# A change to a kernel

A Trainium2 kernel in raw Bass. Each change is traced through the code before it is run; then its result is given, and at the end why.

## The inputs

From the reference program:

~~~python
kernel_name = 'mk_xattn_ffn_d2_seqx_r4_22eaa5'
~~~

The reference program's inputs, by name, type and shape:

~~~text
x: float32 [4, 1024, 256]
ctx_1024: float32 [4, 77, 256]
mask_1x1xSxS2_fk1: float32 [1, 1, 1024, 77]
mask_Bx1xSxS2_bk1: bool [4, 1, 1024, 77]
L0_xattn_wq_w: float32 [256, 256]
L0_xattn_wq_b: float32 [256]
L0_xattn_wk_w: float32 [256, 256]
L0_xattn_wk_b: float32 [256]
L0_xattn_wv_w: float32 [256, 256]
L0_xattn_wv_b: float32 [256]
L0_xattn_wo_w: float32 [256, 256]
L0_xattn_wo_b: float32 [256]
L0_ffn_router: float32 [256, 8]
L0_ffn_experts_gate: float32 [8, 256, 128]
L0_ffn_experts_up: float32 [8, 256, 128]
L0_ffn_experts_down: float32 [8, 128, 256]
L0_ffn_shared_gate: float32 [256, 256]
L0_ffn_shared_up: float32 [256, 256]
L0_ffn_shared_down: float32 [256, 256]
L1_xattn_Wq: float32 [256, 256]
L1_xattn_bq: float32 [256]
L1_xattn_Wk: float32 [256, 256]
L1_xattn_bk: float32 [256]
L1_xattn_Wv: float32 [256, 256]
L1_xattn_bv: float32 [256]
L1_xattn_Wo: float32 [256, 256]
L1_xattn_bo: float32 [256]
L1_ffn_ln1_g: float32 [256]
L1_ffn_ln1_b: float32 [256]
L1_ffn_w1: float32 [1024, 256]
L1_ffn_b1: float32 [1024]
L1_ffn_ln2_g: float32 [1024]
L1_ffn_ln2_b: float32 [1024]
L1_ffn_w2: float32 [256, 1024]
L1_ffn_b2: float32 [256]
~~~

## The kernel

This version passes the check below. Parts that the changes do not touch are left out, as marked.

~~~python
from contextlib import ExitStack
import numpy as np
import concourse.bass as bass
from concourse import mybir
F32 = mybir.dt.float32
F32R = mybir.dt.float32r
BF16 = mybir.dt.bfloat16
U8 = mybir.dt.uint8
ALU = mybir.AluOpType
ACT = mybir.ActivationFunctionType
AX = mybir.AxisListType
P = 128
B, SQ, D = 4, 1024, 256
SK = 77
HEADS, DH = 16, 16
G = D // P
HG = HEADS // G
T = B * SQ // P
TB = SQ // P
CK = -(-HG * SK // P)
LASTK = HG * SK - (CK - 1) * P
QH = P // 4
PAIRS = HG // 2
ROWS_OF_HEADS = P // QH
HQ = HG // ROWS_OF_HEADS
NE, TOPK, DE, DS = 8, 2, 128, 256
CH = NE + DS // P
ST = 4
AHEAD = 2
ROWSETS, XSETS = 4, 3
NG = T // ST
GW = ST * P
ROW = D + 2 * NE
TURNS = 3
TOKENS = T * P
HALF = GW // 2
REGION = TOKENS + 2 * HALF
NH = TOPK * TOKENS // HALF + NE
NQ = NH // 2
WC = 2 * G * D + 2 * D
PIECE, RAW, SPLIT_FROM = 512, 4, 8
PIECES = CH + CH // 2
HID = 1024
KH = HID // P
QUAD = 4
# ... lines 46 to 51 stand in the diff
HUGE = 3e38
MAGIC = 1.5 * 2.0 ** 23
SCORE = DH ** -0.5
def piece(t, width):
    return bass.ds(t * width, width)
def hold(dve, sem, value, spare):
    dve.wait_ge(sem, value)
    dve.memset(spare, 0.0)
def count(eng, sem, n):
    if n > 0:
        eng.wait_ge(sem, n)
def lay_out_steps(step, lead, lag=0):
    for t in range(-lead, T + lag):
        step(t, t % 2, lambda k: 0 <= t + k < T)
def run_steps(eng, step, lead, lag=0):
    first, last = lag, T - lead
    some = lambda t: lambda k: 0 <= t + k < T
    for t in range(-lead, first):
        step(t, t % 2, some(t))
    pairs = (last - first) // 2
    with eng.Fori(0, pairs) as i:
        for u in range(2):
            step(2 * i + (first + u), (first + u) % 2, lambda k: True)
    for t in range(first + 2 * pairs, T + lag):
        step(t, t % 2, some(t))
def run_quads(step):
    lead, lag = 2, 1
    for q in range(-lead, NQ + lag):
        step(q, q // 2, q % 2, lambda k: 0 <= q + k < NQ)
def variance(dve, sb, tiles, v, s_v):
    dve.tensor_scalar(v, sb["mv"][:, tiles, 1], EPS, None, ALU.add).then_inc(s_v, 1)
def inverse_root(act, v, y, n, s_v, s_y):
    act.wait_ge(s_v, n + 1)
    act.activation(y, v, ACT.Ln).then_inc(s_y, 1)
    act.wait_ge(s_y, 2 * n + 1)
    act.activation(y, y, ACT.Exp, scale=-0.5).then_inc(s_y, 1)
def factors(dve, sb, tiles, v, y, n, s_y, s_f, to=("rs", "nm")):
    rs, nm = sb[to[0]][:, tiles], sb[to[1]][:, tiles]
    dve.wait_ge(s_y, 2 * n + 2)
    dve.tensor_tensor(rs, y, y, ALU.mult).then_inc(s_f, 1)
    dve.wait_ge(s_f, 5 * n + 1)
    dve.tensor_tensor(v, v, rs, ALU.mult).then_inc(s_f, 1)
    dve.wait_ge(s_f, 5 * n + 2)
    dve.tensor_scalar(v, v, -0.5, 1.5, ALU.mult, ALU.add).then_inc(s_f, 1)
    dve.wait_ge(s_f, 5 * n + 3)
    dve.tensor_tensor(rs, y, v, ALU.mult).then_inc(s_f, 1)
    dve.wait_ge(s_f, 5 * n + 4)
    dve.scalar_tensor_tensor(nm, sb["mv"][:, tiles, 0], -1.0, rs, ALU.mult, ALU.mult).then_inc(s_f, 1)
def open_norm(pool, sb, tiles, v, step, to):
    pool.tensor_scalar(v, sb["mv"][:, tiles, 1], EPS, None, ALU.add).then_inc(step, 1)
    pool.tensor_scalar(sb[to[1]][:, tiles], sb["mv"][:, tiles, 0], -1.0, None, ALU.mult).then_inc(step, 1)
def close_norm(pool, sb, tiles, v, powers, n, step, to):
    rs, nm = sb[to[0]][:, tiles], sb[to[1]][:, tiles]
    pool.wait_ge(step, 4 * n + 2)
    pool.tensor_tensor(rs, v, powers, ALU.pow).then_inc(step, 1)
    pool.wait_ge(step, 4 * n + 3)
    pool.tensor_tensor(nm, nm, rs, ALU.mult).then_inc(step, 1)
def keep_busy(pe, sb, bank, n):
    for _ in range(n):
        pe.matmul(bank[:, 0:P], sb["ident"][:], sb["ident"][:], start=True, stop=True, skip_group_check=True)
def norm_x(act, sb, t, done):
    act.activation(sb["ha"][:, t, :], sb["x"][:, t, :], ACT.Identity, scale=sb["rs_x"][:, t:t + 1],
                   bias=sb["nm_x"][:, t:t + 1]).then_inc(done, 1)
def offset_x(pool, sb, part):
    first, behind = OFFSETS[part:part + 2]
    own = sb["b2"][:].rearrange("p (a d) -> p a d", a=1).broadcast_to([P, behind - first, D])
    pool.dma_start(sb["x"][:, first:behind, :], own, accum_op=ALU.add).then_inc(sb["biased"][part], 16)
def scale_x(pool, sb, t, step):
    pool.tensor_tensor(sb["ha"][:, t, :], sb["ha"][:, t, :], sb["g1"][:], ALU.mult).then_inc(step, 1)
def shift_x(pool, sb, t, n, step):
    pool.wait_ge(step, n)
    pool.tensor_tensor(sb["ha"][:, t, :], sb["ha"][:, t, :], sb["c1"][:], ALU.add).then_inc(step, 1)
def largest_x(dve, sb, first, n, done):
    dve.tensor_reduce(sb["sa"][:, 0, first:first + n], sb["ha"][:, first:first + n, :], AX.X, ALU.max,
                      apply_absolute_value=True).then_inc(done, 1)
def unit_x(dve, sb, of, done):
    dve.tensor_scalar(sb["sa"][:, 1, of], sb["sa"][:, 0, of], sb["clip"][:, 0:1], 1.0 / 127.0, ALU.max,
                      ALU.mult).then_inc(done, 1)
def inverse_x(dve, sb, of, done):
    dve.reciprocal(sb["sa"][:, 2, of], sb["sa"][:, 1, of]).then_inc(done, 1)
def round_x(pool, sb, t, done):
    tile = sb["ha"][:, t, :]
    pool.tensor_scalar(tile, tile, sb["sa"][:, 2, t:t + 1], MAGIC, ALU.mult, ALU.add).then_inc(done, 1)
def diagonal(pool, sb, t, done):
    pool.tensor_scalar(sb["dg"][t % 2][:], sb["ident"][:], sb["sa"][:, 2, t:t + 1], 1.0, ALU.mult,
# ... lines 137 to 159 left out
def keys_phase(nc, dram, sb):
    with ExitStack() as ctx:
        sem = lambda n: taken(ctx, nc, sb, n + sb["tag"])
        sbt = lambda n, s, d=F32: ctx.enter_context(nc.sbuf_tensor(n + sb["tag"], s, d))
# ... lines 164 to 172 left out
        pst = lambda n, s: ctx.enter_context(nc.psum_tensor(n + sb["tag"], s, F32))
# ... lines 174 to 197 left out
        def _(pool):
# ... lines 199 to 201 left out
            pool.memset(sb["ident"][:], 0.0).then_inc(s_c, 1)
# ... lines 203 to 223 left out
            pool.affine_select(out=sb["ident"][:], in_=sb["ident"][:], compare_op=ALU.not_equal, fill=1.0,
# ... lines 225 to 237 left out
        def _(act):
# ... lines 239 to 246 left out
            for b in range(B):
# ... lines 248 to 250 left out
                act.activation(rep[b % 2][:, :, 0:HG * SK].rearrange("p g (a n) -> p g a n", n=SK),
                               c.broadcast_to([P, G, HG, SK]), ACT.Copy)
                act.activation(rep[b % 2][:, :, HG * SK:CK * P], sb["ctx"][:, :, 0:CK * P - HG * SK],
                               ACT.Copy).then_inc(s_rep, 1)
# ... lines 255 to 328 left out
def attention_phase(nc, dram, sb, layer):
    tag = sb["tag"]
    spent, sb["spent"] = sb["spent"] if layer else [], [] if layer else sb["spent"]
    with ExitStack() as ctx:
        sem = lambda n: taken(ctx, nc, sb, n + tag)
        sbt = lambda n, s, d=F32: ctx.enter_context(nc.sbuf_tensor(n + tag, s, d))
        pst = lambda n, s, d=F32: ctx.enter_context(nc.psum_tensor(n + tag, s, d))
# ... lines 336 to 367 left out
        if layer == 1:
# ... lines 369 to 373 left out
            halves = [slice(i * HID, (i + 1) * HID) for i in range(2)]
            yb = [sb["ha"][:, a * TB:(a + 1) * TB, :] for a in range(TOPK)]
            raw = [sb[n][:].rearrange("p k n -> p (k n)") for n in ("w1", "w2")]
            rounded = [sb[n][:].rearrange("p k n -> p (k n)") for n in ("q1", "q2")]
            ABS, TOTAL, ROWS = (4, 5, 6, 7), 8, (9, 11, 13, 15, 17, 19)
            SCALES, CLIPS, ROUNDS = (24, 25, 28, 29), (26, 27, 30, 31), (27, 28, 31, 32)
# ... lines 380 to 382 left out
        X, K, V, sel, MV = sb["x"], sb["K"], sb["V"], sb["sel"], sb["mv"]
# ... lines 384 to 438 left out
        def _(pool):
# ... lines 440 to 449 left out
            def bias(t):
                pool.wait_ge(normed, t + 1)
                pool.tensor_tensor(X[:, t, :], X[:, t, :], bo[:], ALU.add).then_inc(biased, 1)
# ... lines 453 to 456 left out
            def join(n, a):
# ... lines 458 to 462 left out
                pool.tensor_tensor(X[:, own, :], X[:, own, :], yb[a][:, 2 * n:2 * (n + 1), :], ALU.add).then_inc(joined, 1)
            def second_pair():
                own = X[:, AHEAD:ST, :]
# ... lines 466 to 468 left out
                for n in range(ST - AHEAD):
                    tile = X[:, AHEAD + n, :]
                    pool.tensor_tensor(tile, tile, sb["rep"][n][:, ST * D:(ST + 1) * D], ALU.add).then_inc(first_joined, 1)
            def second_half(a):
                of = X[:, ST:TB, :].rearrange("p t d -> p (t d)")
# ... lines 474 to 478 left out
            def rows_of(t):
                if t == ROWS[0]:
                    pool.wait_ge(sb["mlp_in"], 16 * len(MLP_ROWS))
                    pool.wait_ge(s_q, 2)
                    pool.tensor_scalar(sb["clip"][:], sb["wsi"][:], 1e-5, None, ALU.mult).then_inc(rows_ok, 1)
# ... lines 484 to 486 left out
                for n in range(4):
                    if t == ROWS[2 + n]:
                        row = sb[("g2", "c2")[n // 2]][:, n % 2 * 512:(n % 2 + 1) * 512]
# ... lines 490 to 534 left out
            def step(t, u, has):
# ... lines 536 to 540 left out
                if has(1):
                    bias(t + 1)
# ... lines 543 to 554 left out
        def _(pe):
            def turn_x(t, u):
                pe.wait_ge(normed, t + 1)
                count(pe, xt_sb, t)
                count(pe, pt_sb, J * (t - 3) + J - 2)
                for k in range(G):
                    mm = pe.transpose(spare_half(t)[:, k * P:(k + 1) * P], xn[u][:, k * P:(k + 1) * P], sb["ident"][:])
                mm.then_inc(xt_ps, 1)
            def queries(t, u):
                pe.wait_ge(xt_sb, t + 1)
                count(pe, masked, t)
# ... lines 566 to 571 left out
            def scores(t, u):
                pe.wait_ge(q_sb, t + 1)
                count(pe, masked, t)
# ... lines 575 to 580 left out
            def turn_p(t, u, j):
# ... lines 582 to 587 left out
                count(pe, pt_sb, J * t + j - 1)
                for n in of_chunks(j):
                    g, c = chunks[n]
                    mm = pe.transpose(pT[:, (J * t + j) % 2, (n % 4) * P:(n % 4 + 1) * P],
                                      pr[u][:, g, c * P:(c + 1) * P], sb["ident"][:])
                mm.then_inc(pt_ps, 1)
            def weigh(t, u):
                count(pe, o_norm, t)
# ... lines 596 to 608 left out
            def project(t, u):
                pe.wait_ge(o_norm, t + 1)
                count(pe, added, t)
# ... lines 612 to 615 left out
            def turn_first():
                pe.wait_ge(masked, T)
                for j in range(ST):
                    pe.wait_ge(first_normed, j + 1)
                    for k in range(G):
                        mm = pe.transpose(pS[:, j, k * P:(k + 1) * P], sb["sx"][0][:, j, k * P:(k + 1) * P], sb["ident"][:])
                    mm.then_inc(first_turned, 1)
            def head_turn():
                pe.wait_ge(masked, T)
                pe.wait_ge(x_round, 2)
                for n in range(2):
                    for k in range(G):
                        at = n * D + k * P
                        mm = pe.transpose(pS[:, 2, at:at + P], sb["ha"][:, n, k * P:(k + 1) * P], sb["ident"][:])
# ... lines 630 to 683 left out
        def _(act):
            if layer == 0:
                act.preload_act_table_set("natural_log_exp_and_others")
            def norm(t, u):
                count(act, factor_step, 4 * turned_by(t, own_norm))
                count(act, xt_ps, t - 1)
                act.activation(xn[u], X[:, t, :], ACT.Identity, scale=sb["rs"][:, t:t + 1],
                               bias=sb["nm"][:, t:t + 1]).then_inc(normed, 1)
            def xt_out(t, u):
                act.wait_ge(xt_ps, t + 1)
                count(act, q_ps, t - 1)
                act.activation(xt[u], spare_half(t), ACT.Copy).then_inc(xt_sb, 1)
            def q_out(t, u):
                act.wait_ge(q_ps, t + 1)
                count(act, scored, t - 1)
                for g in range(G):
                    last = act.activation(q[u][:, g * P:(g + 1) * P], asked(g), ACT.Identity,
                                          bias=bqkv[:, 0, g:g + 1])
                last.then_inc(q_sb, 1)
            def exp(t, u):
                act.wait_ge(shifted, t + 1)
                count(act, pt_ps, J * (t - 1))
                act.activation(pr[u][:, :, 0:NS].rearrange("p g (b n) -> p g b n", b=ROWS_OF_HEADS),
                               sm[u][:].rearrange("p (b g n) -> p g b n", b=ROWS_OF_HEADS, g=G), ACT.Exp).then_inc(exped, 1)
            def pt_out(t, u, j):
                if j == 0:
                    count(act, weighed, t - 1)
# ... lines 711 to 714 left out
                act.activation(pt[u][:, lo:lo + n, :].rearrange("p n t -> p (n t)"),
                               pT[:, (J * t + j) % 2, 0:n * P], ACT.Copy).then_inc(pt_sb, 1)
            def inverse(t, u):
# ... lines 718 to 720 left out
                act.activation(rc[u][:], rc[u][:], ACT.Exp, scale=-1.0).then_inc(recips, 1)
            def round_weights(n):
                act.wait_ge(sb["raw_in"][n % RAW], 16 * (n // RAW + 1))
                act.activation(weight_piece(sb, 0, n), raw_part(sb, n % RAW), ACT.Copy).then_inc(sb["split_high"], 1)
# ... lines 725 to 748 left out
            def norm_first(j):
                act.wait_ge(factor_step, 4 * turned_by(j, moe_norm))
                act.activation(sb["sx"][0][:, j, 0:D], X[:, j, :], ACT.Identity, scale=sb["rs"][:, j:j + 1],
                               bias=sb["nm"][:, j:j + 1]).then_inc(first_normed, 1)
            def high_first(j):
                act.wait_ge(first_turned, j + 1)
                act.activation(sb["xh_first"][opening(j)], turned_bank(j), ACT.Copy).then_inc(first_high, 1)
            def with_weights(t, u, has):
# ... lines 757 to 762 left out
                if layer == 1:
                    if t == T - 1:
                        act.wait_ge(head_turned, 1)
                        act.activation(sb["qat_first"][:].rearrange("p n k q -> p (n k q)"), pS[:, 2, :], ACT.Copy,
                                       bias=-MAGIC).then_inc(head_copied, 1)
                    if t in ABS:
                        n, half = ABS.index(t) // 2, halves[ABS.index(t) % 2]
                        act.wait_ge(sb["w_in"], 2 * 16)
                        act.activation(rounded[n][:, half], raw[n][:, half], ACT.Abs,
                                       accum_out=rowsum[:, ABS.index(t):ABS.index(t) + 1]).then_inc(s_abs, 1)
                    if t in ROUNDS:
                        n, half = ROUNDS.index(t) // 2, halves[ROUNDS.index(t) % 2]
                        act.wait_ge(s_clip, ROUNDS.index(t) + 1)
                        act.wait_ge(s_abs, len(ABS))
                        act.activation(rounded[n][:, half], raw[n][:, half], ACT.Copy, bias=-MAGIC).then_inc(w_rounded, 1)
# ... lines 778 to 781 left out
        def _(dve):
            def mask(t, u):
                dve.wait_ge(scored, t + 1)
                count(dve, exped, t - 1)
# ... lines 786 to 792 left out
            def largest(t, u):
                dve.wait_ge(masked, t + 1)
                dve.tensor_reduce(mx[u][:], sm[u][:].rearrange("p (h k) -> p h k", k=SK),
                                  AX.X, ALU.max).then_inc(maxed, 1)
# ... lines 797 to 802 left out
            def normalise(t, u):
                count(dve, projected, t - 1)
                dve.wait_ge(refined, 2 * t + 2)
                dve.scalar_tensor_tensor(ot[u][:], pO[:, 0:D], -1.0, rc[u][:], ALU.mult, ALU.mult).then_inc(o_norm, 1)
            def add(t):
                dve.wait_ge(projected, t + 1)
                dve.wait_ge(biased, t + 1)
                dve.tensor_tensor(X[:, t, :], pA[:, 0:D], X[:, t, :], ALU.add).then_inc(added, 1)
            def stats(t, u):
                dve.wait_ge(added, t + 1)
                dve.bn_stats(st[u][:], X[:, t, :]).then_inc(stated, 1)
# ... lines 814 to 821 left out
            def early_stats(t):
# ... lines 823 to 831 left out
                for n in ahead(t):
                    dve.bn_stats(early[:, n, :], X[:, n, :]).then_inc(early_st, 1)
# ... lines 834 to 837 left out
            def scales():
                dve.wait_ge(s_tot, 1)
                dve.tensor_reduce(wabs[:], pO[:, 0:4].rearrange("p (n h) -> p n h", h=2), AX.X, ALU.add).then_inc(s_q, 1)
                dve.wait_ge(s_q, 1)
                dve.tensor_scalar(sb["wsi"][:], wabs[:], 1.0 / (HID * D), 1e-5, ALU.mult, ALU.max).then_inc(s_q, 1)
                dve.wait_ge(s_q, 2)
                dve.reciprocal(wsc[:], sb["wsi"][:]).then_inc(s_q, 1)
            def quantise(t):
                if t in SCALES:
                    n, half = SCALES.index(t) // 2, halves[SCALES.index(t) % 2]
                    dve.wait_ge(s_q, 3)
                    dve.tensor_scalar(raw[n][:, half], raw[n][:, half], wsc[:, n:n + 1], 1.0, ALU.mult,
                                      ALU.min).then_inc(s_scaled, 1)
                if t in CLIPS:
                    n, half = CLIPS.index(t) // 2, halves[CLIPS.index(t) % 2]
                    dve.wait_ge(s_scaled, CLIPS.index(t) + 1)
                    dve.tensor_scalar(raw[n][:, half], raw[n][:, half], -1.0, MAGIC, ALU.max, ALU.add).then_inc(s_clip, 1)
# ... lines 855 to 915 left out
def moe_phase(nc, dram, sb):
    tag = sb["tag"]
    spent, sb["spent"] = sb["spent"], []
    with ExitStack() as ctx:
        sem = lambda n: taken(ctx, nc, sb, n + tag)
        sbt = lambda n, s, d=F32: ctx.enter_context(nc.sbuf_tensor(n + tag, s, d))
        pst = lambda n, s, d=F32: ctx.enter_context(nc.psum_tensor(n + tag, s, d))
# ... lines 923 to 990 left out
        X = sb["x"][:].rearrange("p t d -> p (t d)")
        f32 = lambda ap: ap.bitcast(F32)
        RS, NM = sb["rs"], sb["nm"]
# ... lines 994 to 1004 left out
        def _(sp):
# ... lines 1006 to 1021 left out
            for q in range(NQ):
# ... lines 1023 to 1025 left out
                for half in range(2):
                    n, to = 2 * q + half, sx[q % 2][:, half * (ST // 2):(half + 1) * (ST // 2), :]
# ... lines 1028 to 1063 left out
        def _(pe):
# ... lines 1065 to 1068 left out
            def turn(g, j):
# ... lines 1070 to 1072 left out
                for k in range(G):
                    mm = pe.transpose(pX[:, k * P:(k + 1) * P], rows[g % ROWSETS][:, j, k * P:(k + 1) * P], sb["ident"][:])
# ... lines 1075 to 1082 left out
            def route_back(g):
                pe.wait_ge(l_sb, g + 1)
                for j in range(ST):
                    mm = pe.transpose(pL[:, j * P:(j + 1) * P], lg[:, j * P:(j + 1) * P], sb["ident"][:])
# ... lines 1087 to 1113 left out
            def down(s, c):
                n = 2 * s + c
                pe.wait_ge(hl_ok, n + 3)
                if c == 0:
                    pe.wait_ge(added, s + 1)
                wh, wl = W[:, NE + c, 2 * G * D:2 * G * D + D], W[:, NE + c, 2 * G * D + D:WC]
                for j in range(ST):
                    h, l = hh[c][:, j * P:(j + 1) * P], hl[c][:, j * P:(j + 1) * P]
                    pe.matmul(pD[:, j, :], h, wh, start=(c == 0 and j % 2 == 0), stop=False, skip_group_check=True)
                    pe.matmul(pD[:, j, :], h, wl, start=False, stop=False, skip_group_check=True)
                    mm = pe.matmul(pD[:, j, :], l, wh, start=False, stop=(c == 1), skip_group_check=True)
                mm.then_inc(dn_ps, 1)
# ... lines 1126 to 1128 left out
            def group(s):
# ... lines 1130 to 1140 left out
                down(s, 0)
                turn_ahead(s, 3)
                down(s, 1)
# ... lines 1144 to 1163 left out
            down(0, 0)
            turn(2, 3)
            down(0, 1)
# ... lines 1167 to 1174 left out
            def quad_turn(q, h, u):
                pe.wait_ge(loaded[u], 32 * (h + 1))
                pe.wait_ge(q_low, 2 * q + 1)
                for k in range(G):
                    for j in range(ST):
                        mm = pe.transpose(bX[k][:, j * P:(j + 1) * P], sx[u][:, j, k * P:(k + 1) * P], sb["ident"][:])
                    mm.then_inc(q_turned, 1)
            def quad_gate_up(q, u):
# ... lines 1183 to 1185 left out
                for half in range(2):
                    own = slice(half * HALF, (half + 1) * HALF)
                    for a in range(2):
                        for k in range(G):
                            at = k * D + a * P
                            mm = three(pe, pGU[u][:, a, own], wb[u][:, half, at:at + P],
                                       wb[u][:, half, G * D + at:G * D + at + P],
# ... lines 1193 to 1244 left out
        def _(act):
# ... lines 1246 to 1249 left out
            def norm(g, j):
# ... lines 1251 to 1254 left out
                act.activation(rows[g % ROWSETS][:, j, 0:D], X[:, piece(t, D)], ACT.Identity, scale=RS[:, bass.ds(t, 1)],
                               bias=NM[:, bass.ds(t, 1)]).then_inc(normed, 1)
            def x_high(g, j):
                u = g % XSETS
                act.wait_ge(xt_ps, ST * g + j + 1)
                act.activation(xh[u][:, :, j * P:(j + 1) * P], pX[:, 0:D].rearrange("p (k n) -> p k n", k=G),
                               ACT.Copy).then_inc(xh_ok, 1)
            def logits_out(g):
                act.wait_ge(l_ps, g + 1)
                act.activation(lg[:], pL[:], ACT.Copy).then_inc(l_sb, 1)
            def replicate(b):
                c = sb["ctx"][:, :, b * SK:(b + 1) * SK].rearrange("p g (a n) -> p g a n", a=1)
                act.activation(copies[b].rearrange("p g (a n) -> p g a n", n=SK), c.broadcast_to([P, G, TURNS, SK]),
                               ACT.Copy).then_inc(s_rep, 1)
            def soft(g):
                act.wait_ge(dist, g + 1)
                act.activation(ex[:], ds_[:], ACT.Silu)
                act.activation(en[:], ds_[:], ACT.Silu, scale=-1.0).then_inc(exped, 1)
# ... lines 1273 to 1275 left out
            def high(s, c):
# ... lines 1277 to 1279 left out
                act.activation(hh[c][:], hf[c][:], ACT.Copy).then_inc(hh_ok, 1)
# ... lines 1281 to 1331 left out
            def quad_high(q, u, k):
                act.wait_ge(q_turned, 2 * q + k + 1)
                act.activation(xh[u][:, k, :], bX[k][:], ACT.Copy).then_inc(q_high, 1)
            def gate_up_weights(q, u):
                act.wait_ge(q_gated, q + 1)
                for half in range(2):
                    n = 2 * q + half
                    at = act.value_load(tab_w[0:1, n:n + 1], min_val=0, max_val=(NE - 1) * WC)
                    last = act.activation(wb[u][:, half, :], flat_w[:, bass.ds(at, 2 * G * D)], ACT.Copy)
# ... lines 1341 to 1344 left out
            def quad_hh(q, u):
                act.wait_ge(q_mixed, q + 3)
                act.wait_ge(q_down, q + 1)
                act.activation(hh[u][:], hf[u][:], ACT.Copy).then_inc(q_hh, 1)
# ... lines 1349 to 1373 left out
        def _(dve):
# ... lines 1375 to 1400 left out
            def compare(g):
# ... lines 1402 to 1405 left out
                dve.tensor_reduce(top[:], lt[:], AX.X, ALU.max).then_inc(r_chain, 1)
# ... lines 1407 to 1410 left out
            def rank_of(g):
# ... lines 1412 to 1420 left out
                dve.tensor_reduce(rank[:], gt[:], AX.X, ALU.add).then_inc(r_chain, 1)
            def choose(g):
# ... lines 1423 to 1426 left out
                dve.tensor_reduce(selb[1 - u][:, ST, :], selb[u][:].rearrange("p s e -> p e s"), AX.X,
# ... lines 1428 to 1431 left out
            def describe(g):
                r = R * g
                dve.wait_ge(exped, g + 1)
                dve.reciprocal(en[:], en[:]).then_inc(r_chain, 1)
# ... lines 1436 to 1439 left out
            def shares(g):
                r = R * g
                dve.wait_ge(r_chain, r + 11)
                dve.tensor_reduce(sums[:, 0, :], ex[:], AX.X, ALU.add).then_inc(r_chain, 1)
                dve.wait_ge(r_chain, r + 13)
                dve.reciprocal(sums[:, 1, :], sums[:, 0, :]).then_inc(r_chain, 1)
# ... lines 1446 to 1451 left out
            def addresses(g):
# ... lines 1453 to 1459 left out
                dve.tensor_reduce(place[:], chosen[:].rearrange("p a j e -> p (a j) e"), AX.X, ALU.add).then_inc(r_chain, 1)
# ... lines 1461 to 1472 left out
            def add(s):
                dve.wait_ge(dn_ps, 2 * s + 4)
                xs = X[:, bass.ds(s * (ST * D), ST * D)]
# ... lines 1476 to 1539 left out
            table([
                lambda: dve.tensor_scalar(room[:], totals, HALF / 2 - 0.5, 1.0 / HALF, ALU.add, ALU.mult),
                lambda: dve.tensor_scalar(room[:], room[:], MAGIC, None, ALU.add),
                lambda: dve.tensor_scalar(room[:], room[:], -MAGIC, None, ALU.add),
# ... lines 1544 to 1546 left out
                lambda: dve.tensor_reduce(owner[:], later[:], AX.X, ALU.add),
# ... lines 1548 to 1552 left out
                lambda: dve.tensor_reduce(offset[:], later[:], AX.X, ALU.add),
# ... lines 1554 to 1569 left out
            def meta(q, h, u):
                dve.wait_ge(loaded[u], 32 * (h + 1))
                for half in range(2):
                    n, j = 2 * q + half, slice(half * (ST // 2), (half + 1) * (ST // 2))
# ... lines 1574 to 1578 left out
                dve.tensor_reduce(of.rearrange("p (j m) -> p j m", m=2), mt[u][:], AX.X, ALU.add).then_inc(m_step, 1)
                dve.wait_ge(m_step, 4 * q + 3)
                to = of.rearrange("p (j m) -> p j m", m=2)[:, :, 1]
                dve.scalar_tensor_tensor(aside[u][:], to, 0.0, spill[:, u, :], ALU.is_equal, ALU.mult).then_inc(m_step, 1)
                dve.wait_ge(m_step, 4 * q + 4)
                dve.tensor_tensor(qidx[:, bass.ds(q * ST, ST)], to, aside[u][:], ALU.add).then_inc(q_meta, 1)
            def quad_product(q, u):
                dve.wait_ge(q_silued, q + 1)
                dve.wait_ge(q_hl, q + 1)
                dve.tensor_tensor(hf[u][:], pGU[u][:, 1, :], sg[u][:], ALU.mult).then_inc(q_mixed, 1)
            def quad_hl(q, u):
                dve.wait_ge(q_hh, q + 1)
                dve.wait_ge(q_down, q + 1)
                dve.tensor_tensor(hl[u][:], hf[u][:], f32(hh[u][:]), ALU.subtract).then_inc(q_hl, 1)
            def quad_out(q, u):
                dve.wait_ge(q_down, q + 3)
                dve.wait_ge(ys_free, q + 1)
                own = cfd[:, bass.ds(q * (ST * 2), ST * 2)].rearrange("p (j m) -> p j m", m=2)[:, :, 0:1]
                dve.tensor_tensor(ys[u][:], pD[:], own.broadcast_to([P, ST, D]), ALU.mult).then_inc(q_out, 1)
            def step(q, h, u, has):
                if has(-1):
                    quad_out(q - 1, 1 - u)
                if has(0):
                    quad_hl(q, u)
                if has(2):
                    quad_low(q + 2, u, 0)
                    quad_low(q + 2, u, 1)
                    meta(q + 2, h + 1, u)
                if has(1):
                    quad_product(q + 1, 1 - u)
            run_quads(step)
            dve.wait_ge(s_bo, 1)
            dve.tensor_tensor(bo[:], bo[:], pX[:, 0:D], ALU.add).then_inc(s_bo, 1)
            for g in range(G):
                dve.wait_ge(s_kt, g + 1)
                dve.tensor_scalar(kt[g], bK[:, g, 0:B * SK], bqkv[:, 1, g:g + 1], SCORE,
                                  ALU.add, ALU.mult).then_inc(s_kc, 1)
            def keys_of(g):
                dve.wait_ge(s_kc, g + 1)
                spread = sb["K1"][:, :, g, :].rearrange("p b (h k) -> p b h k", k=SK)
                of = kt[g].rearrange("p (b a k) -> p b a k", a=1, k=SK).broadcast_to([P, B, HQ, SK])
                own = sb["hmask"][:].rearrange("p (b h a) -> p b h a", b=1, a=1).broadcast_to([P, B, HQ, SK])
                dve.tensor_tensor(spread, of, own, ALU.mult)
            def values(b):
                dve.wait_ge(s_v, b + 1)
                own = sb["sel"][:].rearrange("p c (g w) -> p c g w", g=1).broadcast_to([P, CK, G, P // 2])
                dve.tensor_tensor(sb["V1"][:, b, :, :, :].rearrange("p g c w -> p c g w"),
                                  bV[b % 2][:, 0:CK * P].rearrange("p (c g w) -> p c g w", g=G, w=P // 2),
                                  own, ALU.mult).then_inc(s_vb, 1)
            keys_of(0)
            values(0)
            values(1)
            keys_of(1)
            values(2)
            values(3)
            dve.wait_ge(sb["y_in"][0], 16 * TOPK)
            for a in range(TOPK):
                if a > 0:
                    dve.wait_ge(joined, a)
                dve.tensor_tensor(sb["x"][:, first, :], sb["x"][:, first, :], sx[a][:, first, 0:D], ALU.add).then_inc(joined, 1)
            dve.wait_ge(joined, TOPK)
            for t in range(AHEAD):
                last = dve.bn_stats(st[:, t, :], sb["x"][:, t, :])
            last.then_inc(s_bn, 1)
            dve.wait_ge(s_bn, 1)
            for t in range(AHEAD):
                last = dve.bn_aggr(sb["mv"][:, t, :], st[:, t, :])
            last.then_inc(s_bn, 1)
            dve.wait_ge(s_bn, 2)
            variance(dve, sb, first, vf[:], s_var)
            factors(dve, sb, first, vf[:], yf[:], 0, s_y, s_f)
def mlp_phase(nc, dram, sb):
    with ExitStack() as ctx:
        sem = lambda n: ctx.enter_context(nc.semaphore(n + "_m"))
        sbt = lambda n, s, d=F32: ctx.enter_context(nc.sbuf_tensor(n + "_m", s, d))
        pst = lambda n, s, d=F32: ctx.enter_context(nc.psum_tensor(n + "_m", s, d))
        (factor_step, x_normed, x_step, x_max, x_unit, x_inverse, diag_ok, qx_ok, qat_ps, qat_sb,
         up_ps, gelu_ok, mean_ok, squared, var_ok, rooted, centred, affine, hmax_ok, hs1_ok, hs_ok, qh_ok, qct_ps, qct_sb,
         down_ps, y_ok, half_ok) = (sem(n) for n in (
             "factor_step", "x_normed", "x_step", "x_max", "x_unit", "x_inverse", "diag_ok",
             "qx_ok", "qat_ps", "qat_sb", "up_ps", "gelu_ok", "mean_ok", "squared", "var_ok", "rooted", "centred", "affine",
             "hmax_ok", "hs1_ok", "hs_ok", "qh_ok", "qct_ps", "qct_sb", "down_ps", "y_ok", "half_ok"))
        stored = sb["stored"]
# ... lines 1662 to 1674 stand in the diff
        pA = pst("pA", [P, 2, D])
        pY = pst("pY", [P, 512])
        block = ctx.enter_context(nc.Block())
        out = dram["out"].rearrange("b s d -> (b s) d")
# ... lines 1679 to 1686 stand in the diff
            for t in range(T):
                sp.wait_ge(y_ok, t + 1)
                sp.dma_start(out[t * P:(t + 1) * P, :], tile(t)).then_inc(stored, 16)
            sp.wait_ge(stored, 16 * T)
# ... lines 1691 to 1697 stand in the diff
                pool.wait_ge(x_inverse, t // QUAD)
                round_x(pool, sb, t, qx_ok)
            def turned_scale(t):
                pool.wait_ge(x_inverse, t // QUAD)
                pool.wait_ge(up_ps, t - 1)
                diagonal(pool, sb, t, diag_ok)
            def mean(t, u):
                pool.wait_ge(gelu_ok, t + 1)
                pool.tensor_scalar(col(se[u], 1), col(se[u], 0), -1.0 / HID, None, ALU.mult).then_inc(mean_ok, 1)
            def root(t, u):
                pool.wait_ge(squared, t + 1)
# ... lines 1709 to 1714 stand in the diff
                if has(2):
                    pool.wait_ge(affine, t + 3)
                if has(3):
# ... lines 1718 to 1723 stand in the diff
                if 0 <= n < len(own):
                    if (t + 5) % 2 == 0:
                        pool.wait_ge(x_normed, n + 1)
                        scale_x(pool, sb, XT + n, x_step)
                    else:
                        shift_x(pool, sb, XT + n, t + 5, x_step)
                if t == len(own) + 3:
                    pool.wait_ge(x_normed, len(own))
                    offset_x(pool, sb, len(OFFSETS) - 2)
            run(step)
        @block.tensor
        def _(pe):
            pe.wait_ge(sb["first_up"], 1)
            pe.sem_inc(qat_ps, 1)
            pe.sem_inc(up_ps, 1)
            def turn_x(p):
                count(pe, qx_ok, 2 * p + 2 - QUAD)
                count(pe, qat_sb, p)
                for n in range(2):
                    for k in range(G):
                        mm = pe.transpose(pA[:, n, k * P:(k + 1) * P], ha[:, 2 * p + n, k * P:(k + 1) * P], sb["ident"][:])
                mm.then_inc(qat_ps, 1)
            def offset(t, u):
                count(pe, diag_ok, t + 1 - READY)
                count(pe, gelu_ok, t - 1)
                for n in range(2):
                    half_row = slice(n * 512, (n + 1) * 512)
                    pe.matmul(pU[u][:, half_row], dg[u][:], sb["b1"][:, half_row], start=True, stop=False)
            def up(t, u):
                pe.wait_ge(qat_sb, t // 2 + 1)
                for n in range(2):
                    half_row = slice(n * 512, (n + 1) * 512)
                    for k in range(G):
                        mm = pe.matmul(pU[u][:, half_row], qat[t // 2 % 2][:, t % 2, k, :], sb["q1"][:, k, half_row],
                                       start=False, stop=(k == G - 1))
                mm.then_inc(up_ps, 1)
            def turn_h(t, u):
# ... lines 1761 to 1767 stand in the diff
                count(pe, y_ok, t)
                for k in range(KH):
                    mm = pe.matmul(pY[:, 0:D], qct[u][:, k, :], sb["q2"][:, k, :], start=(k == 0), stop=(k == KH - 1))
                mm.then_inc(down_ps, 1)
            def step(t, u, has):
                if has(1):
# ... lines 1774 to 1787 stand in the diff
            act.sem_inc(qat_sb, 1)
            def x_turned(p):
                act.wait_ge(qat_ps, p + 1)
                count(act, up_ps, 2 * (p - 1))
                act.activation(qat[p % 2][:].rearrange("p n k q -> p (n k q)"), pA[:].rearrange("p n d -> p (n d)"),
# ... lines 1793 to 1799 stand in the diff
                act.activation(sq[:], ge[u][:], ACT.Square, bias=col(se[u], 0), scale=-float(HID),
                               accum_out=col(se[u], 2)).then_inc(squared, 1)
            def h_turned(t, u):
                act.wait_ge(qct_ps, t + 1)
                count(act, down_ps, t - 1)
                act.activation(qct[u][:].rearrange("p k n -> p (k n)"), pC[:], ACT.Copy, bias=-MAGIC).then_inc(qct_sb, 1)
            def gelu(t, u):
                act.wait_ge(up_ps, t + 1)
                count(act, squared, t - 1)
                count(act, centred, t - 1)
                count(act, mean_ok, t - 1)
                act.activation(ge[u][:], pU[u][:], ACT.Gelu, scale=sa[:, 1, t:t + 1],
                               accum_out=col(se[u], 0)).then_inc(gelu_ok, 1)
            def step(t, u, has):
                if has(3):
                    squares(t + 3, 1 - u)
                if has(1):
                    h_turned(t + 1, 1 - u)
                if has(4):
                    gelu(t + 4, u)
                if has(5) and t > -5 and (t + 5) % 2 == 0:
                    x_turned((t + 5) // 2)
                n = (t + 6) // 2
                if t % 2 == 0 and n < len(own):
                    if XT + n == last.start:
                        act.wait_ge(factor_step, 4)
                    norm_x(act, sb, XT + n, x_normed)
                if has(2):
                    h_rounded(t + 2, u)
            run(step)
        @block.vector
# ... lines 1831 to 1859 stand in the diff
                    return
                if phase < 2:
                    first = q * QUAD + 2 * phase
                    count(dve, x_step, 2 * (first + 2 - XT))
                    largest_x(dve, sb, first, 2, x_max)
                elif phase == 2:
                    dve.wait_ge(x_max, 2 * q)
                    unit_x(dve, sb, slice(q * QUAD, (q + 1) * QUAD), x_unit)
                else:
# ... lines 1869 to 1885 stand in the diff
        dram["slots"] = nc.dram_tensor("slots", (NE * REGION, ROW), F32).ap()
        dram["mixed"] = nc.dram_tensor("mixed", (1 + TOPK * TOKENS + 2 * GW, D), F32).ap()
        def keep(name, shape, dt=F32):
            sb[name] = ctx.enter_context(nc.sbuf_tensor(name, shape, dt))
        keep("x", [P, T, D])
        keep("mv", [P, T, 2])
        keep("rs", [P, T])
        keep("nm", [P, T])
        keep("ident", [P, P])
        keep("ones", [P, P])
        keep("hm8", [P, HG])
        keep("hmask", [P, HQ])
        keep("kmask", [P, CK, HG])
        keep("sel", [P, CK, P // 2])
        keep("lower", [P, NE, NE])
        keep("tri", [P, P])
        keep("tok_i", [P, T], mybir.dt.int32)
        keep("nth_i", [P, NH], mybir.dt.int32)
        keep("spill_i", [P, 2, ST], mybir.dt.int32)
        keep("ctx", [P, G, B * SK])
        keep("m1", [P, T, SK], U8)
        keep("wsi", [P, 2])
        for name in ("m0_in", "moe_in", "mlp_in", "w_in", "split_high", "split_low", "stored", "first_up"):
            sb[name] = ctx.enter_context(nc.semaphore(name))
        sb["x_in"] = [ctx.enter_context(nc.semaphore(f"x_in{b}")) for b in range(B)]
        sb["raw_in"] = [ctx.enter_context(nc.semaphore(f"raw_in{n}")) for n in range(RAW)]
        sb["moved"] = [[ctx.enter_context(nc.semaphore(f"moved{u}_{j}")) for j in range(ST)] for u in range(ROWSETS)]
        sb["out_moved"] = [ctx.enter_context(nc.semaphore(f"out_moved{n}")) for n in range(2)]
        sb["got"] = [[ctx.enter_context(nc.semaphore(f"got{a}_{b}")) for b in range(B)] for a in range(TOPK)]
        sb["att_in"] = [ctx.enter_context(nc.semaphore(f"att_in{n}")) for n in range(2)]
        sb["biased"] = [ctx.enter_context(nc.semaphore(f"biased{n}")) for n in range(len(OFFSETS) - 1)]
        for name in ("aw", "bqkv", "bo"):
            sb[name] = [None, None]
        def attention_weights(stack, layer):
            for name, shape in (("aw", [P, G, 4 * D]), ("bqkv", [P, 3, G]), ("bo", [P, D])):
                sb[name][layer] = stack.enter_context(nc.sbuf_tensor(f"{name}{layer}", shape, F32))
        def attention(layer):
            with ExitStack() as att:
                sb["tag"] = f"_a{layer}"
                own = lambda n, shape: att.enter_context(nc.sbuf_tensor(n, shape, F32))
                if layer == 0:
                    sb["K"], sb["V"] = own("K0", [P, B, G, HQ * SK]), own("V0", [P, B, G, CK, P // 2])
                    sb["mask"] = own("mask0", [P, TB, SK])
                    keys_phase(nc, dram, sb)
                else:
                    sb["K"], sb["V"] = sb["K1"], sb["V1"]
                    sb["mask"] = own("mask1", [P, T, SK])
                    sb["w1"], sb["w2"] = own("w1", [P, G, HID]), own("w2", [P, KH, D])
                attention_phase(nc, dram, sb, layer)
        keep("K1", [P, B, G, HQ * SK])
        keep("V1", [P, B, G, CK, P // 2])
        sb["rep"] = [ctx.enter_context(nc.sbuf_tensor(f"rep{i}", [P, G * CK * P], F32)) for i in range(2)]
        sb["sx"] = [ctx.enter_context(nc.sbuf_tensor(f"sx{i}", [P, ST, ROW], F32)) for i in range(2)]
        sb["y_in"] = [ctx.enter_context(nc.semaphore(f"first_in{n}")) for n in range(3)]
        attention_weights(ctx, 1)
        moe = ExitStack()
        sb["rt"] = moe.enter_context(nc.sbuf_tensor("rt", [P, G, NE], F32))
        sb["W"] = moe.enter_context(nc.sbuf_tensor("W", [P, CH, WC], F32R))
        for name, shape in (("wrh", [P, G, P]), ("wrl", [P, G, P]), ("xh_first", [P, G, GW]), ("xl_first", [P, G, GW])):
            sb[name] = moe.enter_context(nc.sbuf_tensor(name, shape, F32R))
        with ExitStack() as first:
            attention_weights(first, 0)
            attention(0)
        sb["tag"] = "_f0"
        moe_phase(nc, dram, sb)
        moe.close()
        for name, w in zip(MLP_ROWS, (D, D, HID, HID, HID, D)):
            keep(name, [P, w])
        keep("ha", [P, T, D])
        keep("sa", [P, 3, T])
        keep("clip", [P, 2])
        keep("rs_x", [P, T])
        keep("nm_x", [P, T])
        sb["dg"] = [ctx.enter_context(nc.sbuf_tensor(f"dg{n}", [P, P], F32)) for n in range(2)]
        keep("qat_first", [P, 2, G, P], BF16)
        keep("q1", [P, G, HID], BF16)
        keep("q2", [P, KH, D], BF16)
        sb["pS"] = ctx.enter_context(nc.psum_tensor("pS", [P, 4, 512], F32))
        attention(1)
        mlp_phase(nc, dram, sb)
def kernel(**inputs):
# ... lines 1967 to 1969 left out
    keep = {
# ... lines 1971 to 1987 left out
        "b1": a["L1_ffn_b1"].reshape(1, HID), "g2": a["L1_ffn_ln2_g"].reshape(1, HID),
        "c2": a["L1_ffn_ln2_b"].reshape(1, HID), "b2": a["L1_ffn_b2"].reshape(1, D),
# ... lines 1990 to 2000 left out
~~~

## The check

Each version is built for the chip and then run in the instruction-level simulator with its race detector on. The run must end, and the outputs must be finite and agree with the reference within bounds. A version can fail by a data race, a semaphore race, a deadlock, NaN or inf, wrong values, a read of memory that it has not written, or a refusal by the build. The simulator fills memory that was never written with NaN and refuses most reads of bytes that still belong to an earlier tile. The race detector takes semaphore waits and drains, with what follows from them, as order. Queue order serves between TensorE's matmuls and transposes, except in the row-tile case below; on another engine it does not order a compute instruction's write after an earlier compute instruction's read, whatever the distance. It also counts as data races, when nothing orders them, two engines on one PSUM bank and 32-partition quadrant, reads included; two matmuls from different row tiles of one tiling mode into one bank and quadrant; and two Pool instructions in which different Q7 cores both read or both write the same 16 partitions, the cores being counted from each operand's start partition. A wait on an engine's compute instruction covers its earlier compute instructions. Most reads of SBUF or PSUM bytes last written under another tensor's name are refused, padding included.

## Change 1, to the kernel above

~~~diff
--- before.py
+++ after.py
@@ -46,6 +46,7 @@
 READY = 2
 XT = T - 10
 OFFSETS = (0, TB, 2 * TB, XT, T)
+HSETS, SSETS = 3, 4
 MLP_ROWS = ("g1", "c1", "b1", "g2", "c2", "b2")
 EPS = 1e-5
 NEG = -1e9
@@ -1662,13 +1663,14 @@
         ha, sa, dg = sb["ha"], sb["sa"], sb["dg"]
         last = slice(T - ST, T)
         vr, powers = sbt("var", [P, ST]), sbt("powers", [P, ST])
+        minus = sbt("minus", [P, 1])
         own = range(XT, T)
         qat = [sb["qat_first"], sbt("qat_second", [P, 2, G, P], BF16)]
         ge = [sbt(f"ge{i}", [P, HID]) for i in range(2)]
-        hn = [sbt(f"hn{i}", [P, HID]) for i in range(2)]
+        hn = [sbt(f"hn{i}", [P, HID]) for i in range(HSETS)]
         sq = sbt("sq", [P, HID])
         se = [sbt(f"se{i}", [P, 8]) for i in range(2)]
-        sc = [sbt(f"sc{i}", [P, 8]) for i in range(2)]
+        sc = [sbt(f"sc{i}", [P, 8]) for i in range(SSETS)]
         qct = [sbt(f"qct{i}", [P, KH, P], BF16) for i in range(2)]
         pU = [sb["pS"][:, 2 * i:2 * i + 2, :].rearrange("p b n -> p (b n)") for i in range(2)]
         pC = pst("pC", [P, HID])
@@ -1679,8 +1681,8 @@
         LEAD = 6
         tile = lambda t: sb["x"][:, t, :]
         col = lambda s, n: s[:, n:n + 1]
-        def run(step):
-            for t in range(-LEAD, T):
+        def run(step, lag=0):
+            for t in range(-LEAD, T + lag):
                 step(t, t % 2, lambda k: 0 <= t + k < T)
         @block.sync
         def _(sp):
@@ -1691,7 +1693,8 @@
         @block.gpsimd
         def _(pool):
             pool.memset(powers[:], -0.5).then_inc(half_ok, 1)
-            pool.wait_ge(half_ok, 1)
+            pool.memset(minus[:], -1.0).then_inc(half_ok, 1)
+            pool.wait_ge(half_ok, 2)
             open_norm(pool, sb, last, vr[:], factor_step, ("rs_x", "nm_x"))
             close_norm(pool, sb, last, vr[:], powers[:], 0, factor_step, ("rs_x", "nm_x"))
             def rounded(t):
@@ -1709,6 +1712,15 @@
                 pool.tensor_scalar(col(se[u], 3), col(se[u], 2), 1.0 / HID ** 3, EPS, ALU.mult, ALU.add).then_inc(var_ok, 1)
                 pool.wait_ge(var_ok, t + 1)
                 pool.tensor_tensor(col(se[u], 4), col(se[u], 3), powers[:, 0:1], ALU.pow).then_inc(rooted, 1)
+            def unit_h(t):
+                own = sc[t % SSETS]
+                pool.wait_ge(hmax_ok, t + 1)
+                pool.tensor_scalar(col(own, 1), col(own, 0), sb["clip"][:, 1:2], 1.0 / 127.0, ALU.max,
+                                   ALU.mult).then_inc(hs1_ok, 1)
+            def inverse_h(t):
+                own = sc[t % SSETS]
+                pool.wait_ge(hs1_ok, t + 1)
+                pool.tensor_tensor(col(own, 2), col(own, 1), minus[:], ALU.pow).then_inc(hs_ok, 1)
             def step(t, u, has):
                 if has(3):
                     mean(t + 3, 1 - u)
@@ -1718,6 +1730,9 @@
                     root(t + 3, 1 - u)
                 if has(7) and t + 7 >= QUAD:
                     rounded(t + 7)
+                if has(2):
+                    unit_h(t + 2)
+                    inverse_h(t + 2)
                 if has(6) and t + 6 >= READY:
                     turned_scale(t + 6)
                 n = (t + 5) // 2
@@ -1761,7 +1776,7 @@
                 pe.wait_ge(qh_ok, t + 1)
                 count(pe, qct_sb, t)
                 for k in range(KH):
-                    mm = pe.transpose(pC[:, k * P:(k + 1) * P], hn[u][:, k * P:(k + 1) * P], sb["ident"][:])
+                    mm = pe.transpose(pC[:, k * P:(k + 1) * P], hn[t % HSETS][:, k * P:(k + 1) * P], sb["ident"][:])
                 mm.then_inc(qct_ps, 1)
             def down(t, u):
                 pe.wait_ge(qct_sb, t + 1)
@@ -1774,14 +1789,12 @@
                     turn_h(t + 1, 1 - u)
                 if has(4) and t > -4:
                     up(t + 4, u)
-                if t == -1:
-                    down(0, 0)
+                if has(0):
+                    down(t, u)
                 if has(5) and t > -5:
                     if (t + 5) % 2 == 0:
                         turn_x((t + 5) // 2)
                     offset(t + 5, 1 - u)
-                if has(1) and t > -1:
-                    down(t + 1, 1 - u)
             run(step)
         @block.scalar
         def _(act):
@@ -1793,7 +1806,8 @@
                                ACT.Copy, bias=-MAGIC).then_inc(qat_sb, 1)
             def h_rounded(t, u):
                 act.wait_ge(hs_ok, t + 1)
-                act.activation(hn[u][:], hn[u][:], ACT.Copy, bias=MAGIC, scale=col(sc[u], 2)).then_inc(qh_ok, 1)
+                own = hn[t % HSETS][:]
+                act.activation(own, own, ACT.Copy, bias=MAGIC, scale=col(sc[t % SSETS], 2)).then_inc(qh_ok, 1)
             def squares(t, u):
                 act.wait_ge(gelu_ok, t + 1)
                 count(act, squared, t)
@@ -1831,29 +1845,24 @@
         def _(dve):
             def centre(t, u):
                 dve.wait_ge(mean_ok, t + 1)
-                count(dve, qct_ps, t - 1)
-                dve.scalar_tensor_tensor(hn[u][:], ge[u][:], col(se[u], 1), sb["g2"][:],
+                count(dve, qct_ps, t + 1 - HSETS)
+                dve.scalar_tensor_tensor(hn[t % HSETS][:], ge[u][:], col(se[u], 1), sb["g2"][:],
                                          ALU.add, ALU.mult).then_inc(centred, 1)
             def scale(t, u):
                 dve.wait_ge(rooted, t + 1)
                 dve.wait_ge(centred, t + 1)
-                dve.scalar_tensor_tensor(hn[u][:], hn[u][:], col(se[u], 4), sb["c2"][:],
+                own = hn[t % HSETS][:]
+                dve.scalar_tensor_tensor(own, own, col(se[u], 4), sb["c2"][:],
                                          ALU.mult, ALU.add).then_inc(affine, 1)
-            def largest_h(t, u):
+            def largest_h(t):
                 dve.wait_ge(affine, t + 1)
-                dve.tensor_reduce(col(sc[u], 0), hn[u][:], AX.X, ALU.max, apply_absolute_value=True).then_inc(hmax_ok, 1)
-            def unit_h(t, u):
-                dve.wait_ge(hmax_ok, t + 1)
-                dve.tensor_scalar(col(sc[u], 1), col(sc[u], 0), sb["clip"][:, 1:2], 1.0 / 127.0, ALU.max,
-                                  ALU.mult).then_inc(hs1_ok, 1)
-            def inverse_h(t, u):
-                dve.wait_ge(hs1_ok, t + 1)
-                dve.reciprocal(col(sc[u], 2), col(sc[u], 1)).then_inc(hs_ok, 1)
-            def result(t, u):
+                dve.tensor_reduce(col(sc[t % SSETS], 0), hn[t % HSETS][:], AX.X, ALU.max,
+                                  apply_absolute_value=True).then_inc(hmax_ok, 1)
+            def result(t):
                 dve.wait_ge(down_ps, t + 1)
                 if t in OFFSETS:
                     dve.wait_ge(sb["biased"][OFFSETS.index(t)], 16)
-                dve.scalar_tensor_tensor(tile(t), pY[:, 0:D], col(sc[u], 1), tile(t), ALU.mult, ALU.add).then_inc(y_ok, 1)
+                dve.scalar_tensor_tensor(tile(t), pY[:, 0:D], col(sc[t % SSETS], 1), tile(t), ALU.mult, ALU.add).then_inc(y_ok, 1)
             def units(t):
                 q, phase = (t + 10) // QUAD, (t + 10) % QUAD
                 if not 1 <= q < T // QUAD:
@@ -1869,17 +1878,15 @@
                     dve.wait_ge(x_unit, q)
                     inverse_x(dve, sb, slice(q * QUAD, (q + 1) * QUAD), x_inverse)
             def step(t, u, has):
-                if has(0):
-                    result(t, u)
+                if has(-1):
+                    result(t - 1)
                 units(t)
                 if has(2):
                     scale(t + 2, u)
-                    largest_h(t + 2, u)
-                    unit_h(t + 2, u)
-                    inverse_h(t + 2, u)
+                    largest_h(t + 2)
                 if has(3):
                     centre(t + 3, 1 - u)
-            run(step)
+            run(step, 1)
 def build(nc, dram):
     with ExitStack() as ctx:
         sb = {"spent": []}
~~~

### Trace

1. Hunks in order.
- Constants: `HSETS, SSETS = 3, 4`.
- Allocation: new `minus` [P,1], `hn` goes from 2 to 3, `sc` from 2 to 4.
- `run` gains `lag`.
- Pool: a second memset raises `half_ok`, and the wait becomes 2. Pool gains `unit_h` and `inverse_h`, raising `hs1_ok` and `hs_ok`, called in `step` for t+2 after `root(t + 3)` and `rounded(t + 7)`.
- PE: `turn_h` reads `hn[t % HSETS]`. `down` runs for t at step t, not for t+1.
- ACT: `h_rounded` uses the new indices.
- DVE: `centre` waits `qct_ps` for t-2. `unit_h` and `inverse_h` leave. `result(t - 1)` replaces `result(t)`, with lag 1.

2. Constants. T = 4*1024/128 = 32, XT = 22, HID = 1024, OFFSETS = (0, 8, 16, 22, 32). The local `own` in the new functions is separate from the phase-level `own` that `len(own)` reads in `step`.

3. Does the third `hn` fit? It adds 4096 bytes per partition. The printed kept tensors alive here come to about 144,176 bytes (`x` and `ha` 32,768 each, rows 15,360, `V1` and `rep` 10,240 each). The phase's own come to about 29,900. The total of about 174,100 is far below 208 KiB.

4. Are the new Pool operands legal and written? `minus` is memset by Pool before `pool.wait_ge(half_ok, 2)`, and Pool alone raises `half_ok`, so value 2 means both memsets. `unit_h` takes a pointer scalar and an immediate, the form `round_x` uses on Pool. `inverse_h` is a Pool `pow` tensor_tensor on [P,1], the form `root` uses with `powers`. All operands are SBUF, as required of GpSimd, which the Trainium skill's PSUM page keeps out of PSUM. The base is at least 1/127 of a positive clip, so x**-1 is finite and equals the reciprocal up to rounding.

5. Same-engine read after write on Pool: `unit_h` writes column 1 and raises `hs1_ok`; `inverse_h` waits `hs1_ok` t+1. Column 0 comes from DVE, and `pool.wait_ge(hmax_ok, t + 1)` covers it. Both closed.

6. `sc` slot reuse, tile t against t-4.
- Column 0: `largest_h(t)` overwrites what Pool `unit_h(t-4)` read. DVE's `scale(t)` waits `rooted` t+1. `root(t)` is in Pool step t-3, after `unit_h(t-4)` in step t-6. A wait covers earlier Pool work.
- Column 1: `unit_h(t)` overwrites what `result(t-4)` (DVE step t-3) read. `largest_h(t)` is in DVE step t-2, and its `hmax_ok` is waited on.
- The Pool read in `inverse_h(t-4)` is ordered through `hs_ok`, `qh_ok`, `qct_ps`, `qct_sb`, `down_ps`, `result(t-4)`, then `hmax_ok`. The same chain covers column 2, read by ACT `h_rounded(t-4)`.
For t=4: `result(0)` is DVE step 1 and `largest_h(4)` is step 2. Right order.

7. Would fewer `sc` slots matter for `result`? `result(t-1)` at step t reads slot (t-1)%4. By then Pool can have written tiles up to t+1, since `largest_h(t+2)` follows `result(t-1)`. Slots (t-1), t, t+1 and t+2 are all distinct modulo 4.

8. `hn` reuse. `centre(t)` waits `qct_ps` ≥ t-2, which means turn_h(0..t-3). t=2 waits for nothing and writes fresh slot 2; t=3 waits for 1; t=31 waits for 29. The earlier DVE `largest_h(t-3)` and ACT `h_rounded(t-3)` precede `turn_h(t-3)` through `hmax_ok`, `hs_ok` and `qh_ok`. Readers and writers all use t%3.

9. Removed DVE waits on `hmax_ok` and `hs1_ok`: does any other access lean on them? Squares(t) writes `se` column 2, read by Pool `root(t-2)`. ACT ran `h_rounded(t-2)` in step t-4 after waiting `hs_ok` t-1, now raised by Pool after `root(t-2)`. That still orders it. `root(t)` rewrites column 4, read by `scale(t-2)`; Pool's `affine` wait covers scale(t-1). `mean(t)` rewrites column 1; `gelu(t)` waited `centred` t-1. DVE's read of column 1 of `sc` in `result(t)` comes after `down_ps`, whose chain holds `inverse_h(t)` and so `unit_h(t)`.

10. PSUM. `down(t)` waits `y_ok` t, so `result(t-1)` has left `pY`; `result(t)` waits `down_ps` t+1. `down(t, u)` at step t uses qct[t%2]; `h_turned(t)` was called with parity t%2. `h_turned(t)` waits `down_ps` t-1, thus down(t-2). `pC` is guarded by `qct_sb` t.

11. Deadlock, a general step s.
- PE: `turn_h(s+1)` needs ACT step s-1; `up(s+4)` needs an x_turned of step s-1 or earlier; `down(s)` needs h_turned(s) (ACT s-1) and result(s-1) (DVE s); `offset(s+5)` needs Pool s-1 and ACT s-1.
- DVE: result(s-1) needs down(s-1) (PE s-1); scale needs root(s+2) (Pool s-1); centre(s+3) needs mean(s+3) (Pool s, its first) and turn_h(s) (PE s-1).
- Pool: mean needs gelu of ACT s-1; the affine wait needs DVE s scale; root needs squares of ACT s, its first; rounded needs units of DVE s at most; unit_h needs largest_h of DVE s; turned_scale waits `up_ps` s+5, which with the initial increment is up(s+4) of PE s.
- ACT: h_turned needs PE s turn_h, gelu needs PE s up, and h_rounded, last, needs Pool s inverse_h.
Could `turned_scale` behind `unit_h` close a loop? PE s reaches `up` without any step-s Pool work. Same-step edges form no cycle.

12. Ends. At t=-2, unit_h(0) meets largest_h(0) of DVE step -2. At t=-1 PE no longer runs down(0); it runs at 0, and result(0) is at DVE step 1. h_turned(2), ACT step 1, needs `down_ps` 1, which is PE step 0. At t=29 unit_h(31) runs; at DVE step 32 `has(-1)` gives result(31), and `units(32)` has q=10 and returns. `y_ok` reaches 32 as SP expects.

13. x tiles: result(22) moves later, still behind `biased[3]`, and `offset_x` waits for all `x_normed`. `x_step` needs for `units` (16 at DVE step 19, met by Pool step 10) are met.

14. The first use of shifted SBUF addresses after the attention phase depends on how blocks end, which the left-out lines do not show. `powers` is memset at that same point, and the later `hn[2]` write sits behind many waits.

15. Weighing: no fault was found. The riskiest new access is Pool rewriting `sc` column 1 while DVE's delayed `result` still needs the older value; `pool.wait_ge(hmax_ok, t + 1)` with four slots closes it. Small remaining risks are rounding of `pow` against reciprocal and unseen block boundaries. The change is expected to pass.

Verdict before the run: it passes the check (chance of passing: 88 in 100).

### Result

The version passed the check. It also gave the right result on a Trainium2 chip.

## Why change 1 passed

A near version failed with a data race:

~~~text
PsumBankConflict: PSUM bank conflict (core 0): PE WRITE(pY_m) and the earlier DVE READ(pY_m) both use PSUM bank 7, partitions 0-31, and nothing orders them: the earlier instruction is DVE instruction #1205 and engine PE is only synchronized with DVE instructions through #1199.
[cut]
~~~

From that version to this one:

~~~diff
--- before.py
+++ after.py
@@ -1682,5 +1682,4 @@
         tile = lambda t: sb["x"][:, t, :]
         col = lambda s, n: s[:, n:n + 1]
-        half = lambda t: pY[:, t % 2 * D:(t % 2 + 1) * D]
         def run(step, lag=0):
             for t in range(-LEAD, T + lag):
@@ -1782,7 +1781,7 @@
             def down(t, u):
                 pe.wait_ge(qct_sb, t + 1)
-                count(pe, y_ok, t - 1)
+                count(pe, y_ok, t)
                 for k in range(KH):
-                    mm = pe.matmul(half(t), qct[u][:, k, :], sb["q2"][:, k, :], start=(k == 0), stop=(k == KH - 1))
+                    mm = pe.matmul(pY[:, 0:D], qct[u][:, k, :], sb["q2"][:, k, :], start=(k == 0), stop=(k == KH - 1))
                 mm.then_inc(down_ps, 1)
             def step(t, u, has):
@@ -1791,12 +1790,10 @@
                 if has(4) and t > -4:
                     up(t + 4, u)
-                if t == -1:
-                    down(0, 0)
+                if has(0):
+                    down(t, u)
                 if has(5) and t > -5:
                     if (t + 5) % 2 == 0:
                         turn_x((t + 5) // 2)
                     offset(t + 5, 1 - u)
-                if has(1) and t > -1:
-                    down(t + 1, 1 - u)
             run(step)
         @block.scalar
@@ -1866,5 +1863,5 @@
                 if t in OFFSETS:
                     dve.wait_ge(sb["biased"][OFFSETS.index(t)], 16)
-                dve.scalar_tensor_tensor(tile(t), half(t), col(sc[t % SSETS], 1), tile(t), ALU.mult, ALU.add).then_inc(y_ok, 1)
+                dve.scalar_tensor_tensor(tile(t), pY[:, 0:D], col(sc[t % SSETS], 1), tile(t), ALU.mult, ALU.add).then_inc(y_ok, 1)
             def units(t):
                 q, phase = (t + 10) // QUAD, (t + 10) % QUAD
~~~

The likeliest place to break was `pY`, the product buffer that PE fills in `down` and DVE reads in `result`. This version waits `count(pe, y_ok, t)` before the matmuls, so `result(t-1)` has finished reading before `down(t)` writes. `result(t)` in turn waits `down_ps` for t+1. With one wait each way, PE and DVE never meet in that bank.

The near version alternated halves of `pY` through `half(t)` and relaxed the wait to `count(pe, y_ok, t - 1)`. The halves are disjoint, but `pY` is [P, 512] in F32, 2 KiB per partition, so both lie in one bank. `down(t)` could then write one half while `result(t-1)` read the other. The message says this: a PE write and an earlier DVE read of `pY_m` in bank 7, with PE synchronized only through #1199 and the read at #1205. The pair is likely `down(t)` against `result(t-1)`.

The rule comes from the check, the message and the Trainium skill's PSUM page: two engines must be ordered per bank and 32-partition quadrant, even at disjoint columns. That page reports wrong data and an error on trn2 for overlapping accesses. The near version on a chip is not run.

The other new risk, late reads of `sc`, is held by `SSETS = 4` and `pool.wait_ge(hmax_ok, t + 1)`.

The trace in hindsight. Step 10 decided it: `down(t)` waits `y_ok` t, so `result(t-1)` has left `pY`. Steps 6 to 8 close the `sc` and `hn` reuse, and step 11 the deadlock question. The last step ranks `sc` column 1 as riskiest; the near run shows that `pY` was also a real risk.

Step 13 is false in "16 at DVE step 19". At step 19 `units` takes `first` = 30 and needs 20, which Pool reaches at step 14; 16 is needed at step 18 and met at Pool step 10. The conclusion stands.

Step 14 rested on left-out lines about how blocks end; the pass settles that doubt for the checker, and the chip run gave the right result.

To carry over. When a PSUM buffer is split into alternating halves or a reader is moved a step later, check that the writer's wait still covers the last read of the whole bank and quadrant, not just of the half being written.
